# A change to a kernel

A Trainium2 kernel in raw Bass for eight cores. Each change is traced through the code before it is run; then its result is given, and at the end why.

## The inputs

From the reference program:

~~~python
kernel_name = 'mk_prb_d1_jaxref_1024_0112c8'
def setup_inputs(seed: int = 0):
    np.random.seed(seed)
    _w = jnp.asarray
    def _L0_attn_setup():
        import jax, jax.numpy as jnp
        import numpy as np
        B, T = (4, 2048)
        D_MODEL = 1024
        N_HEADS = 8
        HEAD_DIM = 256
        KV_LRANK = 64
        def _orthogonalize_per_head(w):
            chunks = w.reshape(N_HEADS, HEAD_DIM, D_MODEL)
            def ns(m):
                A = m @ m.T
                Bm = 1.5 * jnp.eye(HEAD_DIM, dtype=m.dtype) - 0.5 * A
                return Bm @ m
            return jax.vmap(ns)(chunks).reshape(w.shape)
        key = jax.random.key(seed)
        ks = jax.random.split(key, 6)
        def lin(k, out_dim, in_dim):
            bound = 1.0 / np.sqrt(in_dim)
            return jax.random.uniform(k, (out_dim, in_dim), jnp.float32, -bound, bound)
        Wq = _orthogonalize_per_head(lin(ks[0], N_HEADS * HEAD_DIM, D_MODEL))
        return {'x': jax.random.normal(ks[1], (B, T, D_MODEL), jnp.float32), 'Wq': Wq, 'Wkv_down': lin(ks[2], KV_LRANK, D_MODEL), 'Wk_up': lin(ks[3], N_HEADS * HEAD_DIM, KV_LRANK), 'Wv_up': lin(ks[4], N_HEADS * HEAD_DIM, KV_LRANK), 'Wo': lin(ks[5], D_MODEL, N_HEADS * HEAD_DIM)}
    _L0_attn_in = _L0_attn_setup()
    def _L0_ffn_setup():
        import jax, jax.numpy as jnp
        import numpy as np
        BLOCK = 16
        _GRID = jnp.array([0.0, 0.5, 1.0, 1.5, 2.0, 3.0, 4.0, 6.0], dtype=jnp.float32)
        _MID = jnp.array([0.25, 0.75, 1.25, 1.75, 2.5, 3.5, 5.0], dtype=jnp.float32)
        def fp4_quant_dequant(x):
            shape = x.shape
            xb = x.reshape(shape[:-1] + (shape[-1] // BLOCK, BLOCK))
            scale = jnp.max(jnp.abs(xb), axis=-1, keepdims=True) / 6.0
            scale = jnp.maximum(scale, jnp.float32(1e-12))
            xn = xb / scale
            idx = jnp.searchsorted(_MID, jnp.abs(xn))
            q = _GRID[idx] * jnp.sign(xn) * scale
            return q.reshape(shape)
        def fp4_linear(x, w):
            xq = fp4_quant_dequant(x)
            wq = fp4_quant_dequant(w)
            return jnp.einsum('bsk,nk->bsn', xq, wq)
        key = jax.random.key(seed)
        k1, k2, k3, k4 = jax.random.split(key, 4)
        H, I = (1024, 2816)
        x = jax.random.normal(k1, (4, 4096, H), dtype=jnp.float32)
        w_gate = jax.random.normal(k2, (I, H), dtype=jnp.float32) * 0.02
        w_up = jax.random.normal(k3, (I, H), dtype=jnp.float32) * 0.02
        w_down = jax.random.normal(k4, (H, I), dtype=jnp.float32) * 0.02
        return {'x': x, 'w_gate': w_gate, 'w_up': w_up, 'w_down': w_down}
    _L0_ffn_in = _L0_ffn_setup()
    _d = {
        "L0_attn_x": _L0_attn_in["x"],
        "L0_attn_Wq": _L0_attn_in["Wq"],
        "L0_attn_Wkv_down": _L0_attn_in["Wkv_down"],
        "L0_attn_Wk_up": _L0_attn_in["Wk_up"],
        "L0_attn_Wv_up": _L0_attn_in["Wv_up"],
        "L0_attn_Wo": _L0_attn_in["Wo"],
        "L0_ffn_w_gate": _L0_ffn_in["w_gate"],
        "L0_ffn_w_up": _L0_ffn_in["w_up"],
        "L0_ffn_w_down": _L0_ffn_in["w_down"],
    }
    _x0 = _d["L0_attn_x"]
    _d["L0_attn_x"] = jax.random.normal(jax.random.fold_in(jax.random.key(seed), 1), (4, 4096, 1024), dtype=_x0.dtype)
    del _x0
    return _d
~~~

## The kernel

This version passes the check below. Parts that the changes do not touch are left out, as marked.

~~~python
import numpy as np
import contextlib
import concourse.bass as bass
import concourse.mybir as mybir
from concourse.bass_utils import run_bass_kernel_spmd
F32 = mybir.dt.float32
BF16 = mybir.dt.bfloat16
AF = mybir.ActivationFunctionType
ALU = mybir.AluOpType
AX = mybir.AxisListType
D = 1024
TC = 2048
# ... lines 13 to 15 left out
LR = 64
IF = 2816
KC = D // 128
SCALE = 1.0 / 16.0
BOUND2 = (SCALE * 1.02) ** 2
GRID = 2.0 ** 19
SIX = 6.0 * GRID
KADD = 12.5 * 2.0 ** 38
# ... lines 24 to 46 stand in the diff
    if _i >= 1 and _i + 1 < 16:
        UNITS.append(("x", ORD[_i + 1], 0, D))
    UNITS += [("h", _i, c0, cl) for c0, cl in HGR]
NU = len(UNITS)
UNIT_OF = {u[:3]: k for k, u in enumerate(UNITS)}
EVENTS = [(it, c) for it in range(16) for c in range(32)]
NE = len(EVENTS)
def mains_before(job):
    return sum({"K": 1, "Q": 1, "W": 2}.get(b[0], 0) for b in JOBS[:JOBS.index(job)])
def norms_before(job):
    return sum(1 for b in JOBS[:JOBS.index(job)] if b[0] in "KQ")
# ... lines 58 to 67 stand in the diff
    return k == NU - 1 or (UNITS[k][:1] == ("h",) and UNITS[k][2] == HGR[2][0] and UNITS[k + 1][0] == "h")
class Count:
    def __init__(self):
        self.n = 0
# ... lines 72 to 74 left out
def build_program():
    nc = bass.Bass("TRN2", target_bir_lowering=False, dynamic_dma_scratch_size=8192)
    x_tok = nc.dram_tensor("x_tok", [16, 128, 2, D], F32, kind="ExternalInput").ap()
    Wq = nc.dram_tensor("Wq", [8, 128, 2, D], F32, kind="ExternalInput").ap()
    WkvT2 = nc.dram_tensor("WkvT2", [128, KC * 2 * LR], F32, kind="ExternalInput").ap()
    Wku = nc.dram_tensor("Wku", [128, 16 * LR], F32, kind="ExternalInput").ap()
    Wvu = nc.dram_tensor("Wvu", [128, 16 * LR], F32, kind="ExternalInput").ap()
    WoT = nc.dram_tensor("WoT", [4, 128, 4, D], F32, kind="ExternalInput").ap()
    Wg = nc.dram_tensor("Wg", [IF, D], F32, kind="ExternalInput").ap()
    Wu = nc.dram_tensor("Wu", [IF, D], F32, kind="ExternalInput").ap()
    Wd = nc.dram_tensor("Wd", [D, IF], F32, kind="ExternalInput").ap()
    constD = nc.dram_tensor("constD", [128, 168], F32, kind="ExternalInput").ap()
    o_out = nc.dram_tensor("o_out", [TC, D], F32, kind="ExternalOutput").ap()
    xq_scr = nc.dram_tensor("xq_scr", [TC, D], BF16, kind="Internal").ap()
    sums_scr = nc.dram_tensor("sums_scr", [16, 1024], F32, kind="Internal").ap()
    rcp_scr = nc.dram_tensor("rcp_scr", [16, 1024], F32, kind="Internal").ap()
    es = contextlib.ExitStack()
    def sem(name):
        return es.enter_context(nc.semaphore(name))
    def sems(name, n):
        return [sem(f"{name}{i}") for i in range(n)]
    def at(name, shape, dt, off):
        return nc.alloc_sbuf_tensor_at(name, shape, dt, offset=off)
# ... lines 98 to 102 left out
    xr = [at(f"xr{i}", [128, 2, D], F32, R0 + 65536 + 8192 * i if i < 3 else R1 + 8192 * (i - 3)) for i in range(7)]
    WdT = at("WdT", [128, 22, D], BF16, R1)
    WoB = at("WoB", [128, 16, D], BF16, R1)
    Wku_b = at("Wku_b", [128, 16 * LR], BF16, R1 + 32768)
    Wvu_b = at("Wvu_b", [128, 16, LR], BF16, R1 + 32768)
    Wab = at("Wab", [128, 4, KC, 128], BF16, R1 + 34816)
    Wkv_b = at("Wkv_b", [128, KC * 128], BF16, R1 + 43008)
    R2 = R1 + 45056
    latT2 = at("latT2", [128, TB], BF16, R2)
    latN = at("latN", [128, 32 * 128], BF16, R2 + 8192)
    hqT = [at(f"hqT{i}", [128, 22, 128], BF16, R2 + 5632 * i) for i in range(2)]
    gs = [at(f"gs{i}", [128, 512], F32, R2 + 11264 + 2048 * i) for i in range(2)]
    R3 = R2 + 16640
# ... lines 116 to 122 stand in the diff
    P = [at(f"P{i}", [128, D], BF16, R4 + 18432 + 2048 * i) for i in range(4)]
    xnb = [at(f"xnb{i}", [128, D], BF16, R4 + 18432 + 2048 * i) for i in range(4)]
    xo = [at(f"xo{i}", [128, D], F32, R4 + 18432 + 4096 * i) for i in range(2)]
    sraw = at("sraw", [128, 512], F32, R4 + 26624)
    hqo = wqo + [at("hqo2", [128, D], BF16, R4 + 28672)]
    st = [at(f"st{i}", [128, 2, 2, 6], F32, R4 + 26624 + 96 * i) for i in range(2)]
# ... lines 129 to 135 stand in the diff
    bs = at("bs", [128, 1], F32, R4 + 27360)
    diag = at("diag", [128, 8], F32, R4 + 27392)
    rbc = at("rbc", [128, 512], F32, R4 + 28672)
    sq = [at(f"sq{i}", [128, 512], BF16, R4 + 28672 + 1024 * i) for i in range(2)]
    xqT = [at(f"xqT{i}", [128, KC, 128], BF16, R4 + (30720, 26624)[i]) for i in range(2)]
    const = at("const", [128, 168], F32, R4 + 30720)
    ident = at("ident", [128, 128], BF16, R4 + 31392)
    sel = at("sel", [128, 32], BF16, R4 + 31648)
# ... lines 144 to 150 stand in the diff
    bm2 = at("bm2", [128, 64, 2], F32, R5 + 320)
    bmgs = [at(f"bmg{i}", [128, 64], F32, (R5 + 832, R5 + 1088, R5 + 1536)[i]) for i in range(3)]
    rcp = at("rcp", [128, 64], F32, R2 + 16384)
    rs = at("rs", [128, 2, 8], F32, R5 + 1344)
    rrs = at("rrs", [128, 2, 8], F32, R5 + 1408)
    ps = es.enter_context(nc.psum_tensor("ps", [128, 8, 512], F32))
    psT = ps.bitcast(BF16)
    d_const, d_wkv, d_wku, d_wvu = [sem(n) for n in ("d_const", "d_wkv", "d_wku", "d_wvu")]
    d_x = sems("d_x", 7)
    d_xl, d_sl = sem("d_xl"), sem("d_sl")
    d_latn = sems("d_latn", 8)
    s_cast, s_wcast, s_qmax, s_kmax = [sem(n) for n in ("cast", "wcast", "qmax", "kmax")]
    d_woj = sems("d_woj", 4)
    d_win = sems("d_win", 3)
# ... lines 165 to 172 left out
    s_main, s_mainev, s_wab, s_wabev, s_sq, s_nrm = [
        sem(n) for n in ("main", "mainev", "wab", "wabev", "sq", "nrm")]
    s_b2, s_bs, s_diag, s_bb, s_negb = [sem(n) for n in ("b2", "bs", "diag", "bb", "negb")]
    s_sco, s_exp, s_av, s_sev, s_rec, s_ctx, s_vo, s_voev = [
        sem(n) for n in ("sco", "exp", "av", "sev", "rec", "ctx", "vo", "voev")]
    s_dv, s_w, s_mp, s_ma, s_q, s_f, s_xn = [sem(n) for n in ("dv", "w", "mp", "ma", "q", "f", "xn")]
    s_gu, s_sil, s_h, s_dn, s_out = [sem(n) for n in ("gu", "sil", "h", "dn", "out")]
    def tokens(t):
        return x_tok[t // 2, :, t % 2, :]
    def pair_landed(p):
        m = LOAD_OF[("x", p)]
        return d_x[m % 7], 16 * (m // 7 + 1)
    def unit_rows(k):
        kind, i, c0, cl = UNITS[k]
        if kind == "x":
            return tokens(i)
        return {"g": Wg, "u": Wu, "d": Wd}[kind][i * 128:(i + 1) * 128, c0:c0 + cl]
    def out_of(k):
        if k < KF:
            return wqo[k % 2], d_qo[k % 2], 16 * (k // 2)
        return hqo[(k - KF) % 3], d_ho[(k - KF) % 3], 16 * ((k - KF) // 3)
# ... lines 194 to 196 left out
    with nc.Block() as blk:
        @blk.sync
        def _(e):
            def load_part(m):
                kind, i = LOADS[m]
                if m >= 7:
                    before, b = LOADS[m - 7]
                    if before == "w":
# ... lines 205 to 212 stand in the diff
                    e.dma_start(out=xr[m % 7][:, :, :], in_=x_tok[i]).then_inc(d_x[m % 7], 16)
                else:
                    e.dma_start(out=xr[m % 7][:, 0, :], in_=tokens(30)).then_inc(d_x[m % 7], 16)
                    e.dma_start(out=xr[m % 7][:, 1, :], in_=tokens(31)).then_inc(d_xl, 16)
            def load(k):
                if k > 2:
                    e.wait_ge(s_q, k - 2)
                e.dma_start(out=win[k % 3][:, 0:UNITS[k][3]], in_=unit_rows(k)).then_inc(d_win[k % 3], 16)
            def put(k):
                kind, i, c0, cl = UNITS[k]
                e.wait_ge(s_f, k + 1)
                buf, done, _ = out_of(k)
                if kind == "x":
                    e.dma_start(out=xq_scr[i * 128:(i + 1) * 128, :], in_=buf[:, :]).then_inc(done, 16)
                    return
                if kind == "g":
                    dst = WgT[:, :, i * 128:(i + 1) * 128]
                elif kind == "u":
                    dst = WuT[:, :, i * 128:(i + 1) * 128]
                elif kind == "d":
                    dst = WdT[:, c0 // 128:(c0 + cl) // 128, i * 128:(i + 1) * 128]
                else:
                    dst = hqT[i % 2][:, c0 // 128:(c0 + cl) // 128, :]
                e.dma_start(out=dst, in_=buf[:, 0:cl], transpose=True).then_inc(done, 16)
            def lat_transpose(c):
                e.wait_ge(s_mainev, mains_before(f"K{KLAST[c]}") + 1)
                e.dma_start(out=latN[:, c * 512:(c + 1) * 512].rearrange("p (k m) -> p k m", m=128)[:, :, 64:128],
                            in_=latT2[0:64, c * 512:(c + 1) * 512], transpose=True).then_inc(d_latn[c], 16)
            def load_xqT(i):
                t = ORD[i]
                _, done, before = out_of(UNIT_OF[("x", t, 0)])
                e.wait_ge(done, before + 16)
                e.dma_start(out=xqT[i % 2][:, :, :], in_=xq_scr[t * 128:(t + 1) * 128, :], transpose=True).then_inc(d_xqT[i % 2], 16)
            e.dma_start(out=const[:], in_=constD).then_inc(d_const, 16)
            for m in range(len(LOADS)):
                load_part(m)
# ... lines 249 to 273 stand in the diff
                put(k)
            e.wait_ge(d_sum, 32 * 16)
            load_xqT(1)
            e.wait_ge(s_av, 512)
            for k in range(KF, NU):
                kind, i, c0, _ = UNITS[k]
                if kind == "h" and c0 == 0 and i >= 2:
                    e.wait_ge(s_dn, i - 1)
# ... lines 282 to 290 stand in the diff
        @blk.gpsimd
        def _(e):
            e.memset(powr[:, 0:2], -0.5).then_inc(s_prep, 1)
            e.memset(powr[:, 2:4], 0.5).then_inc(s_prep, 1)
# ... lines 295 to 298 left out
            def rescale(k):
                F = UNITS[k][3]
# ... lines 301 to 305 left out
                e.tensor_tensor(out=dst[:, 0:F].rearrange("p (b w) -> p b w", w=16),
                                in0=Mb[k % 2][:, 0:F].rearrange("p (b w) -> p b w", w=16),
                                in1=bmg(k)[:, 0:NB].unsqueeze(2).broadcast_to([128, NB, 16]),
                                op=ALU.mult).then_inc(s_f, 1)
            def normal(k, src):
                c = UNITS[k][1]
                e.tensor_scalar(out=win[k % 3][:, :], in0=src, scalar1=nmr[:, c:c + 1], scalar2=rstd[:, c:c + 1],
                                op0=ALU.add, op1=ALU.mult).then_inc(s_xn, 1)
            e.wait_ge(s_prep, 6)
            def inverse_deviation(n, c0, cl):
                c = slice(c0, c0 + cl)
                e.wait_ge(s_mv, n + 1)
                e.tensor_scalar(out=sd[:, c], in0=mv[:, c, 1], scalar1=1e-5, scalar2=1.0, op0=ALU.add,
                                op1=ALU.mult).then_inc(s_sd, 1)
                e.tensor_scalar(out=nmr[:, c], in0=mv[:, c, 0], scalar1=-1.0, scalar2=1.0, op0=ALU.mult,
                                op1=ALU.mult).then_inc(s_nm, 1)
                e.wait_ge(s_sd, n + 1)
                e.tensor_tensor(out=rstd[:, c], in0=sd[:, c], in1=powr[:, 0:cl], op=ALU.pow).then_inc(s_rs, 1)
                e.wait_ge(s_nm, n + 1)
                e.wait_ge(s_rs, n + 1)
            def apply(t):
                if t >= 4:
                    e.wait_ge(s_tr, t - 3)
# ... lines 329 to 351 stand in the diff
            e.wait_ge(s_b2, 1)
            e.tensor_tensor(out=bs[:, :], in0=b2[:, :], in1=powr[:, 2:3], op=ALU.pow).then_inc(s_bs, 1)
            e.wait_ge(s_main, N_MAIN)
            e.dma_start(out=Wvu_b[:].rearrange("p c l -> p (c l)"), in_=Wvu).then_inc(d_wvu, 16)
# ... lines 356 to 373 left out
                    e.wait_ge(s_ctx, it)
                e.dma_start(out=rbc[0:64, :], in_=rcp_scr[it:it + 1, 0:512].broadcast_to([64, 512])).then_inc(d_rbc, 16)
                e.dma_start(out=rbc[64:128, :], in_=rcp_scr[it:it + 1, 512:1024].broadcast_to([64, 512])).then_inc(d_rbc, 16)
# ... lines 377 to 383 stand in the diff
                for step, k in enumerate(att_units(it)):
                    if it >= 1 and step == 0:
# ... lines 386 to 391 stand in the diff
                    if it >= 1 and step == 1:
                        inverse_spread(it - 1)
            sums_out(15)
# ... lines 395 to 398 left out
            def load_xo(i):
                if i >= 2:
                    e.wait_ge(d_st[i % 2], 16 * (i // 2))
                e.dma_start(out=xo[i % 2][:, :], in_=tokens(ORD[i])).then_inc(d_xo[i % 2], 16)
            def store(i):
                t = ORD[i]
# ... lines 405 to 408 left out
            for k in (KF - 2, KF - 1):
                e.wait_ge(out_of(k)[1], out_of(k)[2] + 16)
            for k in range(KF, NU):
                kind, i, c0, _ = UNITS[k]
                if k == KF + 2:
                    e.wait_ge(s_ctx, 16)
                if not at_once(k):
                    e.wait_ge(s_w, k + 2)
                rescale(k)
                if kind == "h" and c0 == 0 and i >= 2:
                    store(i - 2)
                if kind == "h" and c0 == HGR[1][0] and i >= 2:
                    load_xo(i)
                if kind == "h" and c0 == 0 and k + 3 < NU and UNITS[k + 3][0] == "x":
                    e.wait_ge(d_win[k % 3], 16 * (loads_before(k + 3) + 1))
                    normal(k + 3, win[k % 3][:, :])
            store(14)
            e.wait_ge(s_out, 16)
            e.dma_start(out=o_out[ORD[15] * 128:(ORD[15] + 1) * 128, 0:512], in_=xo[1][:, 0:512]).then_inc(d_st[1], 16)
# ... lines 428 to 430 left out
        def _(e):
# ... lines 432 to 440 left out
            def norm(job):
                r = norms_before(job)
                e.wait_ge(s_sq, r + 1)
                if job[0] == "K":
                    ci = int(job[1:])
                    if 2 <= ci < 8:
                        e.wait_ge(s_kmax, ci - 1)
                    c0, cl = KCH[ci]
                    s0 = c0 % 512
                    e.matmul(ps[:, KBANK[ci], s0:s0 + cl], selk[:, :], sq[r % 2][:, 0:cl],
                             start=True, stop=True).then_inc(s_nrm, 1)
                else:
                    j, g = int(job[1]), QGROUP_OF[job]
                    if g >= 2:
                        e.wait_ge(s_qmax, g - 1)
                    e.matmul(ps[32 * j:32 * j + 32, 4 + g % 2, :], sel[:, :], sq[r % 2][:, :],
                             start=True, stop=True).then_inc(s_nrm, 1)
            def main(job, w, c0, cl):
                n = mains_before(job)
                if n >= 2:
                    e.wait_ge(s_mainev, n - 1)
                for kc in range(KC):
                    mm = e.matmul(ps[:, n % 2, 0:cl], w(kc), xnT[:, kc, c0:c0 + cl],
                                  start=(kc == 0), stop=(kc == KC - 1))
# ... lines 465 to 470 stand in the diff
                        e.wait_ge(s_mainev, n + half - 1)
                    for kc in range(4 * half, 4 * half + 4):
                        for a in range(2):
                            m0 = (kc % 4) * 128 + a * 64
# ... lines 475 to 495 stand in the diff
                    wab(job)
                if job[0] == "Q":
                    j, qc = int(job[1]), int(job[2])
                    e.wait_ge(s_mainev, mains_before(f"W{j}") + 2)
                    e.wait_ge(s_trev, 4 * qc + 4)
                    main(job, lambda kc: Wab[:, j, kc, :], 512 * qc, 512)
# ... lines 502 to 505 left out
            def scores(ev):
                it, c = EVENTS[ev]
                qc, j = it // 4, it % 4
                for a in range(2):
                    r = slice(64 * a, 64 * a + 64)
                    mm = e.matmul(ps[:, 2 * (ev % 2) + a, :], latT2[r, c * 128:(c + 1) * 128],
                                  qT[r, j, qc * 512:(qc + 1) * 512], start=True, stop=True)
                mm.then_inc(s_sco, 1)
            def wvo(it, n, m):
                j, b = VO_AT[it], 4 + 2 * ((it + 1) % 2)
                if n == 0 and m == 0:
                    e.wait_ge(d_wvu, 16)
                    e.wait_ge(d_woj[j], 16)
                    e.wait_ge(s_ctx, it)
                for h in range(2):
                    hc = (2 * j + h) * 2 + m
                    mm = e.matmul(ps[h * 64:(h + 1) * 64, b + n, :], Wvu_b[:, hc, :],
                                  WoB[:, hc, n * 512:(n + 1) * 512], start=(m == 0), stop=(m == 1))
                if n == 1 and m == 1:
                    mm.then_inc(s_vo, 1)
            def context(ev):
# ... lines 527 to 529 left out
                if c == 0 and it - 1 in VO_AT:
                    e.wait_ge(s_voev, VO_AT[it - 1] + 1)
# ... lines 532 to 534 left out
                for n, w0 in enumerate((c * 128 + 64, c * 128)):
                    for a in range(2):
                        mm = e.matmul(ps[64 * a:64 * a + 64, b + n, :], latN[:, w0:w0 + 64],
# ... lines 538 to 543 left out
            e.matmul(ps[:, 6, 0:8], ones[:, :], diag[:, :], start=True, stop=True).then_inc(s_bb, 1)
            for ev in range(2, NE + 2):
                e.wait_ge(s_exp, ev - 1)
                if ev < NE:
# ... lines 548 to 555 stand in the diff
                    cg = 6 * t + ci
                    if cg == 2:
                        e.wait_ge(s_ctx, 15)
# ... lines 559 to 561 left out
                    for kc in range(KC):
                        e.matmul(ps[:, b, 0:cl], xqT[t % 2][:, kc, :], WgT[:, kc, c0:c0 + cl],
                                 start=(kc == 0), stop=(kc == KC - 1))
                    for kc in range(KC):
                        mm = e.matmul(ps[:, b + 1, 0:cl], xqT[t % 2][:, kc, :], WuT[:, kc, c0:c0 + cl],
                                      start=(kc == 0), stop=(kc == KC - 1))
                    mm.then_inc(s_gu, 1)
            def down(i):
                t = ORD[i]
# ... lines 571 to 574 left out
                for j in range(4):
                    for n in range(2):
                        e.matmul(ps[:, 6 + n, :], qT[:, j, t * 128:(t + 1) * 128],
                                 Wvo[:, j, n * 512:(n + 1) * 512], start=(j == 0), stop=False)
                for c in range(22):
                    if c in (0, 8, 16):
                        _, done, before = out_of(UNIT_OF[("h", i, c * 128)])
                        e.wait_ge(done, before + 16)
                    for n in range(2):
                        mm = e.matmul(ps[:, 6 + n, :], hqT[i % 2][:, c, :],
                                      WdT[:, c, n * 512:(n + 1) * 512], start=False, stop=(c == 21))
                mm.then_inc(s_dn, 1)
            def last_down():
                t = ORD[15]
                e.wait_ge(s_h, 94)
                for j in range(4):
                    for n in range(2):
                        e.matmul(ps[:, n, :], qT[:, j, t * 128:(t + 1) * 128],
# ... lines 593 to 602 left out
                for n in range(2):
                    for c in range(16, 22):
                        mm = e.matmul(ps[:, n, :], hqT[1][:, c, :], WdT[:, c, n * 512:(n + 1) * 512],
# ... lines 606 to 609 left out
            for t in range(16):
                gate_up(t)
                if t == 1:
                    for k in (KF - 2, KF - 1):
# ... lines 614 to 618 left out
        def _(e):
            e.preload_act_table(AF.Exp)
            def evict_t(p):
                for t in (2 * p, 2 * p + 1):
                    e.wait_ge(s_tr, t + 1)
                    e.activation(out=xnT[:, :, t * 128:(t + 1) * 128],
                                 in_=psT[:, 2 + t % 2, :].rearrange("p (c n) -> p c n", c=KC),
                                 func=AF.Identity).then_inc(s_trev, 1)
            def evict_main(job, dst, cl):
                n, r = mains_before(job), norms_before(job)
                src = ps[:, n % 2, 0:cl]
                e.wait_ge(s_main, n + 1)
# ... lines 631 to 633 left out
                e.activation(out=dst, in_=src, func=AF.Identity).then_inc(s_mainev, 1)
            def evict_wab(job):
                n, j = mains_before(job), int(job[1])
                for half in range(2):
# ... lines 638 to 668 stand in the diff
                    j, qc = int(job[1]), int(job[2])
                    evict_main(job, qT[:, j, qc * 512:(qc + 1) * 512], 512)
            e.wait_ge(s_negb, 1)
            for ev in range(NE):
                src = ps[:, 2 * (ev % 2):2 * (ev % 2) + 2, :]
# ... lines 674 to 682 left out
            def silu(i, g):
                for ci in (2 * g, 2 * g + 1):
                    cg, cl = 6 * i + ci, HCH[ci][1]
                    e.wait_ge(s_gu, cg + 1)
                    if cg >= 2:
                        e.wait_ge(s_h, cg - 1)
                    e.activation(out=gs[cg % 2][:, 0:cl], in_=ps[:, 2 * (cg % 3), 0:cl], func=AF.Silu).then_inc(s_sil, 1)
            for i in range(16):
                k1 = UNIT_OF[("h", i, 0)]
                if UNITS[k1 - 1][0] == "x":
# ... lines 693 to 700 left out
        def _(v):
            dv = Count()
            def blocks(k):
                F = UNITS[k][3]
                return win[k % 3][:, 0:F].rearrange("p (b w) -> p b w", w=16)
            def block_max(k):
                NB = UNITS[k][3] // 16
                v.tensor_reduce(out=bm2[:, 0:NB, 0], in_=blocks(k), axis=AX.X, op=ALU.max,
                                apply_absolute_value=True).then_inc(s_dv, 1)
                if k >= 3:
                    v.wait_ge(s_f, k - 2)
                v.wait_ge(s_dv, dv.up())
                v.tensor_reduce(out=bmg(k)[:, 0:NB], in_=bm2[:, 0:NB, :], axis=AX.X, op=ALU.max).then_inc(s_dv, 1)
                v.wait_ge(s_dv, dv.up())
                v.reciprocal(rcp[:, 0:NB], bmg(k)[:, 0:NB]).then_inc(s_dv, 1)
                return dv.up()
            def to_unit(k, ready):
                NB = UNITS[k][3] // 16
                v.wait_ge(s_dv, ready)
                v.scalar_tensor_tensor(out=blocks(k), in0=blocks(k), scalar=-SHRINK * SIX,
                                       in1=rcp[:, 0:NB].unsqueeze(2).broadcast_to([128, NB, 16]),
# ... lines 722 to 731 stand in the diff
            def to_grid_down(k, up):
                F = UNITS[k][3]
                v.wait_ge(s_dv, up)
                v.scalar_tensor_tensor(out=Mb[k % 2][:, 0:F], in0=Mb[k % 2][:, 0:F], scalar=KADD,
                                       in1=win[k % 3][:, 0:F], op0=ALU.add, op1=ALU.subtract).then_inc(s_q, 1)
            def to_grid(k):
                to_grid_down(k, to_grid_up(k))
            def from_grid(k):
                F = UNITS[k][3]
                NB = F // 16
                dst, done, before = out_of(k)
                v.wait_ge(s_q, k + 1)
                if before:
                    v.wait_ge(done, before)
                v.scalar_tensor_tensor(out=dst[:, 0:F].rearrange("p (b w) -> p b w", w=16),
                                       in0=Mb[k % 2][:, 0:F].rearrange("p (b w) -> p b w", w=16),
                                       scalar=1.0 if UNITS[k][0] == "x" else 1.0 / (SIX * SIX),
                                       in1=bmg(k)[:, 0:NB].unsqueeze(2).broadcast_to([128, NB, 16]),
                                       op0=ALU.mult, op1=ALU.mult).then_inc(s_f, 1)
            def key_norms(c):
                v.wait_ge(s_nrm, norms_of(f"K{KLAST[c]}"))
                v.tensor_reduce(out=km[:, c:c + 1], in_=ps[:, 6 + c % 2, :], axis=AX.X, op=ALU.max).then_inc(s_kmax, 1)
            def query_norms(g):
                v.wait_ge(s_nrm, norms_of(QGROUPS[g][-1]))
                v.tensor_reduce(out=qm[:, g:g + 1], in_=ps[:, 4 + g % 2, :], axis=AX.X, op=ALU.max).then_inc(s_qmax, 1)
            def statistics(n, p, tiles):
                for a in tiles:
                    for hf in range(2):
                        v.bn_stats(out=st[n % 2][:, a, hf, :],
                                   in_=xr[LOAD_OF[("x", p)] % 7][:, a, hf * 512:(hf + 1) * 512]).then_inc(s_dv, 1)
# ... lines 762 to 767 left out
            def pair(p):
                v.wait_ge(*pair_landed(p))
                v.wait_ge(s_dv, dv.n)
# ... lines 771 to 786 stand in the diff
            v.tensor_copy(out=sel[:, :], in_=const[:, 136:168]).then_inc(s_con, 1)
            v.memset(ps[:, 4, :], 0.0).then_inc(s_con, 1)
# ... lines 789 to 821 stand in the diff
            statistics(15, 15, (0,))
# ... lines 823 to 836 stand in the diff
            v.wait_ge(s_dv, dv.up())
            v.tensor_scalar(out=b2[:, :], in0=qmx[:, :], scalar1=kmx[:, 0:1], scalar2=BOUND2,
                            op0=ALU.mult, op1=ALU.mult).then_inc(s_b2, 1)
            v.wait_ge(s_bs, 1)
            v.tensor_scalar(out=diag[:, :], in0=const[:, 0:8], scalar1=bs[:, 0:1], scalar2=-1.0,
                            op0=ALU.mult, op1=ALU.mult).then_inc(s_diag, 1)
            v.wait_ge(s_bb, 1)
            v.tensor_reduce(out=negB[:, :], in_=ps[:, 6, 0:8].rearrange("p (j a) -> p j a", a=2), axis=AX.X,
                            op=ALU.min).then_inc(s_negb, 1)
            def sums_evict(it):
# ... lines 847 to 849 left out
                v.tensor_copy(out=sraw[:, :], in_=ps[:, 5 + 2 * (it % 2), :]).then_inc(s_sev, 1)
# ... lines 851 to 853 left out
            def context_evict(it):
                qc, j = it // 4, it % 4
                v.wait_ge(d_rbc, 32 * (it + 1))
                v.tensor_tensor(out=qT[:, j, qc * 512:(qc + 1) * 512], in0=ps[:, 4 + 2 * (it % 2), :], in1=rbc[:, :],
                                op=ALU.mult).then_inc(s_ctx, 1)
# ... lines 859 to 884 stand in the diff
            from_grid(KF - 1)
            sums_evict(15)
            def add(i):
                v.wait_ge(s_dn, i + 1)
                v.wait_ge(d_xo[i % 2], 16 * (i // 2 + 1))
                v.tensor_tensor(out=xo[i % 2][:, :].rearrange("p (c n) -> p c n", c=2),
                                in0=xo[i % 2][:, :].rearrange("p (c n) -> p c n", c=2), in1=ps[:, 6:8, :],
                                op=ALU.add).then_inc(s_out, 1)
            for k in range(KF, NU):
                kind, i, g0, _ = UNITS[k]
                if kind == "x":
                    v.wait_ge(s_xn, tokens_upto(k))
                else:
                    for ci in (g0 // 512, g0 // 512 + 1):
                        cg = 6 * i + ci
                        c0, cl = HCH[ci]
                        v.wait_ge(s_sil, cg + 1)
                        v.tensor_tensor(out=win[k % 3][:, c0 - g0:c0 - g0 + cl], in0=gs[cg % 2][:, 0:cl],
                                        in1=ps[:, 2 * (cg % 3) + 1, 0:cl], op=ALU.mult).then_inc(s_h, 1)
                    v.wait_ge(s_h, 6 * i + g0 // 512 + 2)
                inverted = block_max(k)
                if k > KF and not at_once(k - 1):
                    to_grid(k - 1)
                to_unit(k, inverted)
                if k == KF:
                    recip(15)
                if k == KF + 1:
                    context_evict(15)
                if kind == "h" and g0 == 0 and i >= 2:
                    add(i - 2)
                if at_once(k):
                    to_grid(k)
            add(14)
            v.wait_ge(d_xo[1], 16 * 8)
            for n in range(2):
                v.wait_ge(s_dn, 16 + n)
                v.tensor_tensor(out=xo[1][:, n * 512:(n + 1) * 512], in0=xo[1][:, n * 512:(n + 1) * 512],
                                in1=ps[:, n, :], op=ALU.add).then_inc(s_out, 1)
# ... lines 923 to 965 left out
~~~

## The check

Each version is built for the chip and then run in the instruction-level simulator with its race detector on. The run must end, and the outputs must be finite and agree with the reference within bounds. A version can fail by a data race, a semaphore race, a deadlock, NaN or inf, wrong values, a read of memory that it has not written, or a refusal by the build. The simulator fills memory that was never written with NaN and refuses most reads of bytes that still belong to an earlier tile.

## Change 1, to the kernel above

~~~diff
--- before.py
+++ after.py
@@ -24,23 +24,23 @@
 SHRINK = 1.0 - 2.0 ** -22
 HCH = [(0, 512), (512, 512), (1024, 512), (1536, 512), (2048, 512), (2560, 256)]
 HGR = [(0, 1024), (1024, 1024), (2048, 768)]
-ORD = [0, 2, 1, 3, 4, 5, 6, 7, 8, 9, 10, 11, 12, 13, 14, 15]
-VO_AT = {3: 0, 4: 1, 5: 2, 6: 3}
+ORD = [0, 1, 2, 3, 4, 5, 6, 7, 8, 9, 10, 11, 12, 13, 14, 15]
+VO_AT = {4: 0, 5: 1, 6: 2, 7: 3}
 LOADS = [("x", 0), ("x", 1), ("w", 0), ("w", 1), ("x", 2), ("x", 3), ("w", 2), ("w", 3), ("x", 4), ("x", 5),
          ("w", 4), ("w", 5), ("x", 6), ("x", 7), ("w", 6), ("w", 7)] + [("x", p) for p in range(8, 16)]
 LOAD_OF = {v: m for m, v in enumerate(LOADS)}
-JOBS = """T0 T1 K0 C0 C1 W0 Q00 T2 T3 K1 Q01 C2 C3 W1 Q10 Q11 T4 T5 K2 W2 Q02 Q20 Q12 Q21 T6 Q22 T7 W3 K3 Q03
-          T8 Q30 Q13 T9 Q31 Q23 T10 K4 Q32 T11 Q33 T12 K5 T13 T14 K6 K7 T15 K8""".split()
+JOBS = """T0 T1 K0 W0 Q00 T2 T3 K1 Q01 W1 Q10 Q11 T4 T5 K2 Q02 Q12 W2 Q20 Q21 T6 Q22 T7 K3 Q03 T8 Q13 W3
+          Q30 T9 Q31 Q23 T10 K4 Q32 T11 Q33 T12 K5 T13 T14 K6 K7 T15 K8""".split()
 KCH = [(512 * c, 512) for c in range(7)] + [(3584, 256), (3840, 256)]
 KBANK = [6, 7, 6, 7, 6, 7, 6, 7, 7]
 KLAST = [0, 1, 2, 3, 4, 5, 6, 8]
-QGROUPS = [["Q00"], ["Q01", "Q10"], ["Q11", "Q02", "Q20"], ["Q12", "Q21"], ["Q22", "Q03", "Q30"],
-           ["Q13", "Q31", "Q23"], ["Q32"], ["Q33"]]
+QGROUPS = [["Q00"], ["Q01", "Q10"], ["Q11", "Q02"], ["Q12", "Q20"], ["Q21"], ["Q22", "Q03", "Q13", "Q30"],
+           ["Q31", "Q23"], ["Q32"], ["Q33"]]
 QGROUP_OF = {q: g for g, qs in enumerate(QGROUPS) for q in qs}
-UNITS = [("x", t, 0, D) for t in ORD[:2]]
-KA = len(UNITS)
-UNITS += [("g", i, 0, D) for i in range(22)] + [("u", i, 0, D) for i in range(22)]
+UNITS = [("g", i, 0, D) for i in range(22)] + [("u", i, 0, D) for i in range(22)]
 K_GU = len(UNITS)
+UNITS += [("x", t, 0, D) for t in ORD[:2]]
+K_D = len(UNITS)
 UNITS += [("d", i, c0, cl) for i in range(8) for c0, cl in HGR]
 KF = len(UNITS)
 for _i in range(16):
@@ -58,10 +58,9 @@
 def norms_of(job):
     return norms_before(job) + 1
 def att_units(it):
-    n = KF - KA
-    return range(KA + n * it // 16, KA + n * (it + 1) // 16)
+    return range(KF * it // 16, KF * (it + 1) // 16)
 def loads_before(k):
-    return sum(1 for m in range(k % 3, k, 3) if m >= KA and UNITS[m][0] != "h")
+    return sum(1 for m in range(k % 3, k, 3) if UNITS[m][0] != "h")
 def tokens_upto(k):
     return sum(1 for m in range(k + 1) if UNITS[m][0] == "x")
 def at_once(k):
@@ -116,7 +115,7 @@
     qT = at("qT", [128, 4, TC], BF16, R3)
     Wvo = at("Wvo", [128, 4, D], BF16, R3 + 16384)
     R4 = R3 + 26624
-    Wq_b = at("Wq_b", [128, 4, D], BF16, R3 + 16384)
+    Wq_b = [at("Wq_b0", [128, 4, D], BF16, R3 + 16384), at("Wq_b1", [128, 4, D], BF16, R3 + 59392 + 1472)]
     win = [at(f"win{i}", [128, D], F32, R4 + 4096 * i) for i in range(3)]
     Mb = [at("Mb0", [128, D], BF16, R4 + 12288), at("Mb1", [128, D], BF16, R3 + 24576)]
     wqo = [at(f"wqo{i}", [128, D], BF16, R4 + 14336 + 2048 * i) for i in range(2)]
@@ -129,7 +128,7 @@
     mv = at("mv", [128, 32, 2], F32, R4 + 26816)
     sd = at("sd", [128, 32], F32, R4 + 27072)
     km = at("km", [128, 8], F32, R4 + 27200)
-    qm = at("qm", [128, 8], F32, R4 + 27232)
+    qm = at("qm", [128, 9], F32, R4 + 27424)
     kmx = at("kmx", [128, 1], F32, R4 + 27264)
     qmx = at("qmx", [128, 1], F32, R4 + 27296)
     b2 = at("b2", [128, 1], F32, R4 + 27328)
@@ -144,7 +143,7 @@
     selk = at("selk", [128, 128], BF16, R4 + 31712)
     ones = at("ones", [128, 128], F32, R4 + 31968)
     R5 = R4 + 32768
-    powr = at("powr", [128, 4], F32, R5 + 1504)
+    powr = at("powr", [128, 4], F32, R5)
     negB = at("negB", [128, 4], F32, R5 + 32)
     rstd = at("rstd", [128, 32], F32, R5 + 64)
     nmr = at("nmr", [128, 32], F32, R5 + 192)
@@ -205,8 +204,6 @@
                         e.wait_ge(s_cast, b + 1)
                     else:
                         e.wait_ge(s_apply, 2 * b + 2)
-                        if b < KA:
-                            e.wait_ge(s_xn, b + 1)
                 if kind == "w":
                     e.dma_start(out=xr[m % 7][:, :, :], in_=Wq[i]).then_inc(d_x[m % 7], 16)
                 elif i < 15:
@@ -249,25 +246,21 @@
                 if m == 1:
                     e.dma_start(out=win[1][:, :], in_=WkvT2).then_inc(d_wkv, 16)
                     e.dma_start(out=win[2][:, :], in_=Wku).then_inc(d_wku, 16)
-                if m == 13:
-                    put(0)
-                if m == 15:
-                    put(1)
+                if m == 18:
                     lat_transpose(0)
-                if m == 18:
+                if m == 19:
                     lat_transpose(1)
-                if m == 21:
-                    lat_transpose(2)
             e.wait_ge(s_wcast, 2)
-            for k in range(KA, KA + 3):
+            for k in range(3):
                 load(k)
-            for c in range(3, 8):
+            for c in range(2, 8):
                 lat_transpose(c)
-            for k in range(KA, KF):
-                if k == KA:
+            for k in range(KF):
+                if k == 0:
                     e.wait_ge(s_main, N_MAIN)
-                if k == UNIT_OF[("d", 0, 0)]:
+                if k == K_D:
                     e.wait_ge(s_vo, 4)
+                if k == K_D + 2:
                     load_xqT(0)
                 if k + 3 < KF:
                     load(k + 3)
@@ -282,9 +275,9 @@
                 if kind == "h" and c0 == 0 and k + 3 < NU and UNITS[k + 3][0] == "x":
                     load(k + 3)
                 put(k)
-                if kind == "h" and c0 == 0 and 1 <= i < 15:
-                    e.wait_ge(s_gu, 6 * i)
-                    load_xqT(i + 1)
+                if kind == "x":
+                    e.wait_ge(s_gu, 6 * (ORD.index(i) - 1))
+                    load_xqT(ORD.index(i))
             e.wait_ge(s_out, 17)
             e.dma_start(out=o_out[ORD[15] * 128:(ORD[15] + 1) * 128, 512:1024], in_=xo[1][:, 512:1024]).then_inc(d_sl, 16)
             e.wait_ge(d_sl, 16)
@@ -329,23 +322,10 @@
                 e.tensor_scalar(out=xnb[t % 4][:, :], in0=xr[LOAD_OF[("x", t // 2)] % 7][:, t % 2, :],
                                 scalar1=nmr[:, t:t + 1], scalar2=rstd[:, t:t + 1], op0=ALU.add,
                                 op1=ALU.mult).then_inc(s_apply, 1)
-            def cast(h):
-                m = LOAD_OF[("w", h)]
-                e.wait_ge(d_x[m % 7], 16 * (m // 7 + 1))
-                e.wait_ge(s_main, mains_before(f"W{h // 2 - 1}") + 2)
-                e.tensor_scalar(out=Wq_b[:, 2 * (h % 2):2 * (h % 2) + 2, :], in0=xr[m % 7][:, :, :], scalar1=1.0,
-                                scalar2=1.0, op0=ALU.mult, op1=ALU.mult).then_inc(s_cast, 1)
             for p in range(15):
                 inverse_deviation(p, 2 * p, 2)
                 apply(2 * p)
                 apply(2 * p + 1)
-                if p < KA:
-                    if p == 1:
-                        e.wait_ge(s_wcast, 1)
-                    normal(p, xr[LOAD_OF[("x", p)] % 7][:, 0, :])
-                if p in (5, 7):
-                    cast(p - 1)
-                    cast(p)
             for t in (30, 31):
                 inverse_deviation(t - 15, t, 1)
                 apply(t)
@@ -377,7 +357,8 @@
             def square(k):
                 cl = UNITS[k][3]
                 e.wait_ge(s_w, k + 1)
-                e.wait_ge(s_f, k - 1)
+                if k >= 2:
+                    e.wait_ge(s_f, k - 1)
                 e.tensor_tensor(out=Mb[k % 2][:, 0:cl], in0=win[k % 3][:, 0:cl], in1=win[k % 3][:, 0:cl],
                                 op=ALU.mult).then_inc(s_mp, 1)
             for it in range(16):
@@ -386,6 +367,9 @@
                         sums_out(it - 1)
                     if it >= 1 and step == 1:
                         inverse_out(it - 1)
+                    if UNITS[k][0] == "x":
+                        e.wait_ge(d_win[k % 3], 16 * (loads_before(k) + 1))
+                        normal(k, win[k % 3][:, :])
                     square(k)
                     if it >= 1 and step == 0:
                         sums_spread(it - 1)
@@ -465,6 +449,8 @@
                 mm.then_inc(s_main, 1)
             def wab(job):
                 n, j = mains_before(job), int(job[1])
+                if j == 0:
+                    e.wait_ge(s_wcast, 2)
                 e.wait_ge(s_cast, 2 * j + 2)
                 for half in range(2):
                     if n + half >= 2:
@@ -475,21 +461,20 @@
                             for c in range(2):
                                 hc = 4 * j + 2 * a + c
                                 mm = e.matmul(ps[:, (n + half) % 2, m0:m0 + 64],
-                                              Wq_b[:, 2 * a + c, kc * 128:(kc + 1) * 128], Wku_b[:, hc * 64:hc * 64 + 64],
+                                              Wq_b[j % 2][:, 2 * a + c, kc * 128:(kc + 1) * 128], Wku_b[:, hc * 64:hc * 64 + 64],
                                               start=(c == 0), stop=(c == 1))
                     mm.then_inc(s_main, 1)
             e.wait_ge(s_prep, 6)
             e.wait_ge(s_con, 4)
-            e.wait_ge(s_wcast, 2)
             last = None
             for job in JOBS:
-                if job[0] == "C":
-                    continue
                 if job[0] == "T":
                     transposes(int(job[1:]))
                 if job[0] == "K":
                     ci = int(job[1:])
                     c0, cl = KCH[ci]
+                    if ci == 0:
+                        e.wait_ge(s_wcast, 1)
                     e.wait_ge(s_trev, (c0 + cl) // 128)
                     main(job, lambda kc: Wkv_b[:, kc * 128:(kc + 1) * 128], c0, cl)
                 if job[0] == "W":
@@ -548,8 +533,8 @@
                     scores(ev)
                 context(ev - 2)
                 it, c = EVENTS[ev - 2]
-                if it in VO_AT and 21 <= c < 25:
-                    wvo(it, (c - 21) // 2, (c - 21) % 2)
+                if it in VO_AT and 27 <= c < 31:
+                    wvo(it, (c - 27) // 2, (c - 27) % 2)
             def gate_up(t):
                 e.wait_ge(d_xqT[t % 2], 16 * (t // 2 + 1))
                 for ci, (c0, cl) in enumerate(HCH):
@@ -638,31 +623,23 @@
                     e.wait_ge(s_main, n + half + 1)
                     e.activation(out=Wab[:, j, 4 * half:4 * half + 4, :].rearrange("p k m -> p (k m)"),
                                  in_=ps[:, (n + half) % 2, :], func=AF.Identity).then_inc(s_mainev, 1)
-            def cast(h):
-                m = LOAD_OF[("w", h)]
-                e.wait_ge(d_x[m % 7], 16 * (m // 7 + 1))
-                if h >= 2:
-                    e.wait_ge(s_main, mains_before(f"W{h // 2 - 1}") + 2)
-                e.activation(out=Wq_b[:, 2 * (h % 2):2 * (h % 2) + 2, :], in_=xr[m % 7][:, :, :],
-                             func=AF.Identity).then_inc(s_cast, 1)
             def square(k):
                 cl = UNITS[k][3]
                 e.wait_ge(s_w, k + 1)
                 if k >= 2:
                     e.wait_ge(s_f, k - 1)
                 e.activation(out=Mb[k % 2][:, 0:cl], in_=win[k % 3][:, 0:cl], func=AF.Square).then_inc(s_ma, 1)
-            e.wait_ge(d_wkv, 16)
-            e.activation(out=Wkv_b[:, :], in_=win[1][:, :], func=AF.Identity).then_inc(s_wcast, 1)
-            e.wait_ge(d_wku, 16)
-            e.activation(out=Wku_b[:, :], in_=win[2][:, :], func=AF.Identity).then_inc(s_wcast, 1)
             for job in JOBS:
                 if job[0] == "T":
                     evict_t(int(job[1:]))
+                if job == "T1":
+                    e.wait_ge(d_wkv, 16)
+                    e.activation(out=Wkv_b[:, :], in_=win[1][:, :], func=AF.Identity).then_inc(s_wcast, 1)
+                    e.wait_ge(d_wku, 16)
+                    e.activation(out=Wku_b[:, :], in_=win[2][:, :], func=AF.Identity).then_inc(s_wcast, 1)
                 if job[0] == "K":
                     c0, cl = KCH[int(job[1:])]
                     evict_main(job, latT2[:, c0:c0 + cl], cl)
-                if job[0] == "C":
-                    cast(int(job[1:]))
                 if job[0] == "W":
                     evict_wab(job)
                 if job[0] == "Q":
@@ -722,10 +699,10 @@
                                        op0=ALU.mult, op1=ALU.mult).then_inc(s_w, 1)
             def to_grid_up(k):
                 F = UNITS[k][3]
-                if KA <= k < KF:
-                    v.wait_ge(s_mp, k - KA + 1)
+                if k < KF:
+                    v.wait_ge(s_mp, k + 1)
                 else:
-                    v.wait_ge(s_ma, k + 1 if k < KA else KA + k - KF + 1)
+                    v.wait_ge(s_ma, k - KF + 1)
                 v.scalar_tensor_tensor(out=win[k % 3][:, 0:F], in0=Mb[k % 2][:, 0:F], scalar=KADD,
                                        in1=win[k % 3][:, 0:F], op0=ALU.add, op1=ALU.add).then_inc(s_dv, 1)
                 return dv.up()
@@ -771,16 +748,13 @@
                 if p >= 2:
                     v.wait_ge(s_mv, p - 1)
                 statistics(p, p, (0, 1))
-            def token_unit(k):
-                v.wait_ge(s_xn, k + 1)
-                to_unit(k, block_max(k))
-                if k >= 2:
-                    v.wait_ge(s_f, k - 1)
-                v.wait_ge(s_w, k + 1)
-                v.tensor_tensor(out=Mb[k % 2][:, :], in0=win[k % 3][:, :], in1=win[k % 3][:, :],
-                                op=ALU.mult).then_inc(s_ma, 1)
-                to_grid(k)
-                from_grid(k)
+            def cast(j):
+                for h in (2 * j, 2 * j + 1):
+                    m = LOAD_OF[("w", h)]
+                    v.wait_ge(d_x[m % 7], 16 * (m // 7 + 1))
+                    if j >= 2:
+                        v.wait_ge(s_main, mains_before(f"W{j - 2}") + 2)
+                    v.tensor_copy(out=Wq_b[j % 2][:, 2 * (h % 2):2 * (h % 2) + 2, :], in_=xr[m % 7][:, :, :]).then_inc(s_cast, 1)
             v.wait_ge(s_prep, 6)
             v.wait_ge(d_const, 16)
             v.tensor_copy(out=ident[:, :], in_=const[:, 8:136]).then_inc(s_con, 1)
@@ -789,33 +763,35 @@
             v.memset(ps[:, 5, :], 0.0).then_inc(s_con, 1)
             pair(0)
             pair(1)
-            token_unit(0)
+            cast(0)
             pair(2)
             pair(3)
             key_norms(0)
-            token_unit(1)
+            cast(1)
+            pair(4)
             query_norms(0)
-            pair(4)
             pair(5)
             key_norms(1)
+            cast(2)
             pair(6)
             query_norms(1)
             pair(7)
+            query_norms(2)
+            cast(3)
+            pair(8)
             key_norms(2)
-            pair(8)
-            query_norms(2)
             pair(9)
             query_norms(3)
             pair(10)
+            query_norms(4)
+            pair(11)
             key_norms(3)
-            pair(11)
-            query_norms(4)
             pair(12)
             query_norms(5)
             pair(13)
+            query_norms(6)
+            pair(14)
             key_norms(4)
-            pair(14)
-            query_norms(6)
             v.wait_ge(*pair_landed(15))
             v.wait_ge(s_dv, dv.n)
             v.wait_ge(s_mv, 14)
@@ -823,14 +799,15 @@
             v.wait_ge(d_xl, 16)
             v.wait_ge(s_mv, 15)
             statistics(16, 15, (1,))
+            query_norms(7)
             key_norms(5)
-            query_norms(7)
+            query_norms(8)
             key_norms(6)
-            v.wait_ge(d_win[KA % 3], 16 * (loads_before(KA) + 1))
-            to_unit(KA, block_max(KA))
+            v.wait_ge(d_win[0], 16)
+            to_unit(0, block_max(0))
             key_norms(7)
             v.wait_ge(s_kmax, 8)
-            v.wait_ge(s_qmax, 8)
+            v.wait_ge(s_qmax, len(QGROUPS))
             v.tensor_reduce(out=kmx[:, :], in_=km[:, :], axis=AX.X, op=ALU.max).then_inc(s_dv, 1)
             dv.up()
             v.tensor_reduce(out=qmx[:, :], in_=qm[:, :], axis=AX.X, op=ALU.max).then_inc(s_dv, 1)
@@ -859,26 +836,28 @@
             def wvo_evict(j):
                 v.wait_ge(s_vo, j + 1)
                 v.tensor_copy(out=Wvo[:, j, :].rearrange("p (c n) -> p c n", c=2),
-                              in_=ps[:, 4 + 2 * (j % 2):6 + 2 * (j % 2), :]).then_inc(s_voev, 1)
+                              in_=ps[:, 6 - 2 * (j % 2):8 - 2 * (j % 2), :]).then_inc(s_voev, 1)
             for it in range(16):
                 for step, k in enumerate(att_units(it)):
-                    if k == KA:
+                    if it - 1 in VO_AT and step == 0:
+                        wvo_evict(VO_AT[it - 1])
+                    if k == 0:
                         continue
+                    if UNITS[k][0] == "x":
+                        v.wait_ge(s_xn, tokens_upto(k))
                     v.wait_ge(d_win[k % 3], 16 * (loads_before(k) + 1))
                     inverted = block_max(k)
                     up = to_grid_up(k - 1)
-                    if k - 2 >= KA:
+                    if k >= 2:
                         from_grid(k - 2)
                     to_grid_down(k - 1, up)
                     if it >= 1 and step == 0:
                         sums_evict(it - 1)
                     if it >= 1 and step == 1:
                         recip(it - 1)
+                    if it >= 1 and step == 3:
+                        context_evict(it - 1)
                     to_unit(k, inverted)
-                    if it >= 1 and step == 2:
-                        context_evict(it - 1)
-                    if step == 3 and it in VO_AT:
-                        wvo_evict(VO_AT[it])
             up = to_grid_up(KF - 1)
             from_grid(KF - 2)
             to_grid_down(KF - 1, up)
~~~

### Trace

1. Hunks in order.
 - Schedule: ORD is the identity, VO_AT moves to {4..7}, JOBS loses C jobs, QGROUPS has nine groups, KA disappears, UNITS starts with g/u and places x units 0 and 1 at 44 and 45.
 - att_units and loads_before: recounted over KF.
 - Wq_b becomes two buffers. qm grows to 9 columns at R4+27424. powr moves to R5.
 - Sync: s_xn wait gone from load_part; put(0)/put(1) gone; lat_transpose points and load_xqT points move.
 - GpSimd: cast and the early normal removed; square guarded; normal added in the attention loop.
 - PE: s_wcast waits moved into K0 and W0; wvo at c 27..30.
 - ACT: casts removed, Wkv/Wku casts after T1.
 - DVE: token_unit replaced by cast(j); norm order changed; wvo_evict moved to step 0 of the next it with banks swapped; context_evict at step 3; s_xn wait added.

2. Bytes. diag ends at R4+27424 and qm takes 27424..27460, below rbc at 28672. powr takes R5..R5+16, below negB at R5+32. Wq_b1 starts at R3+59392+1472 = R5+1472, just after rrs (1408+64), and ends at R5+9664. It covers bmgs[2] at R5+1536. That buffer serves a late unit; unit 0 uses another if bmg(k) cycles by three (definition left out). DVE key_norms after W3 already imply that PE finished reading Wq_b1.

3. Space. xnT's visible neighbours put R1 at R0+90112 (xr[2] ends there). R2 = R0+135168, R3 = R0+151808, R5 = R0+211200, end R0+220864. 224 KiB minus the 8192 scratch is 221184. Whether the end fits depends on R0; R0's line is left out.

4. Is every query group legal? Job order is Q00, Q01, Q10, Q11, Q02, Q12, Q20, Q21, Q22, Q03, Q13, Q30, Q31, Q23, Q32, Q33. Groups follow it, and no group repeats a j, so rows `32 * j:32 * j + 32` stay distinct; group 5 has j = 2,0,1,3. Old rows in a bank are real norms, harmless in a maximum. Each W precedes its Qs.

5. Can the prologue stall? cast(0) needs m=2,3, unconditional. cast(1) needs m=7, waiting s_apply 2; pair(4) needs m=8, s_apply 4; pair(5) needs m=9, s_cast 1. cast(2) needs m=10, s_cast 2, and m=11, s_apply 6. cast(3) needs m=14, s_cast 4, and m=15, s_apply 10 (pair 4, already done). Later m=17,18,21,22 need s_cast 5..8, all done after cast(3). Group 5's norm waits s_qmax 4, reached by query_norms(3), earlier than query_norms(5); group 8 waits 7, reached by query_norms(6). K4's norm waits s_kmax 3, from key_norms(2). No cycle appears in the printed order.

6. Moved weight casts: K0 waits s_wcast 1 and W0 waits 2; ACT casts right after T1's evictions and before K0's. Loads 0..2 into win follow `e.wait_ge(s_wcast, 2)`. Ordered.

7. wvo banks: it=4 gives b = 4+2*(5%2) = 6, j=0, and wvo_evict(0) reads `6 - 2*0` = 6..8. it=5 gives 4, and j=1 reads 4..6. They agree. wvo waits s_ctx it, so the earlier context in that pair is evicted. PE context of it+1 waits s_voev, incremented at DVE step 0 before anything waiting on that context.

8. att_units counts: KF = 44+2+24 = 70. it=0 is 0..3; it=1 is 4..7; it=2 is 8..12; it=15 is 65..69. Every iteration has at least four units, so step 3 exists.

9. Where do the x units fall? 70*10//16 = 43 and 70*11//16 = 48, so it=10 is 43, 44, 45, 46, 47. Unit 44 (x) is step 1, unit 45 step 2.

10. GpSimd at it=10, step 1: in order, `inverse_out(it - 1)` = inverse_out(9), then `normal(44, win[2])`, which increments s_xn, then square(44). d_win[2] needs 16*(14+1) = 240; the load does not depend on s_xn, only on s_q 42.

11. DVE at it=10, step 1, k=44: `v.wait_ge(s_xn, tokens_upto(k))` with tokens_upto(44) = 1 comes first. Then block_max(44), to_grid_up(43), from_grid(42), to_grid_down(43), and only then `recip(it - 1)` = recip(9).

12. Could s_xn already be 1? The only increment printed is in normal(), and its prologue calls are deleted. Units 0..43 are g and u, so normal(44) is the first call. s_xn stands at 0 when DVE arrives.

13. Does inverse_out(9) need recip(9)? The bodies of inverse_out and recip are left out. The data flow is printed: rbc is loaded from rcp_scr row `it`, context_evict multiplies by it, and rs/rrs, rcp_scr and s_rec serve that route. Sending the inverse out before recip has made it would be wrong already in the passing version, where inverse_out came only at step 1 alongside recip. So inverse_out(9) has to wait for recip(9). In the old loop this closed, because DVE ran recip before the to_unit that square awaited and no attention unit needed s_xn.

14. The cycle: DVE waits s_xn 1 from normal(44); GpSimd reaches normal(44) only past inverse_out(9); that waits for recip(9), which DVE issues after the s_xn wait. GpSimd and DVE each follow program order; the Trainium skill gives ScalarE/VectorE/GpSimdE queues as strict FIFO. No other engine can increment s_xn.

15. Other places: load_xqT(0) at k=46 waits d_qo[0] ≥ 352+16, after put(44) is issued; xqT[0] overwrites const/ident/ones long after their last use. These are sound but come after the stall. In the FFN loop, kind "x" loads follow the h put, without the recip ordering.

16. Weighing: banks, bytes and prologue hold as far as printed. The cycle in step 14 is independent of timing and is met at it=10, before any output is stored. The unseen wait inside inverse_out is the only inference. The forecast is that the run stops with DVE and GpSimd waiting on each other.

Verdict before the run: it deadlocks (chance of passing: 6 in 100).

### Result

The version deadlocked.

~~~text
DeadlockException: Deadlock detected!
simulate(): machine quiescent with 5 timeline(s) still parked — deadlock:
  Core 0: DVE waits for PL, PL waits for DVE.
  Core 0: DVE is stuck at I-11789 (EventSemaphore, just before kernel.py:685): xn (Sem181) is 0 and must be >= 1. PL I-1113 (TensorScalarPtr, kernel.py:305) would add 1, but comes 3 instructions after I-1110, where PL is stuck; 15 more instructions would add to it.
  Core 0: PL is stuck at I-1110 (EventSemaphore, just before kernel.py:349): rec (Sem171) is 9 and must be >= 10. DVE I-11805 (Reciprocal, kernel.py:830) would add 1, but comes 16 instructions after I-11789, where DVE is stuck; 6 more instructions would add to it.
  Core 0: ACT is stuck at I-9851 (EventSemaphore, just before kernel.py:657): sco (Sem167) is 355 and must be >= 356. PE I-4946 (Matmult, kernel.py:496) would add 1, but comes 7 instructions after I-4939, where PE is stuck; 156 more instructions would add to it.
  Core 0: PE is stuck at I-4939 (EventSemaphore, just before kernel.py:522): ctx (Sem172) is 9 and must be >= 10. DVE I-11840 (TensorTensor, kernel.py:834) would add 1, but comes 51 instructions after I-11789, where DVE is stuck; 6 more instructions would add to it.
  Core 0: SP is stuck at I-359 (EventSemaphore, just before kernel.py:233): f (Sem180) is 42 and must be >= 43. PL I-1271 (TensorTensor, kernel.py:299) would add 1, but comes 161 instructions after I-1110, where PL is stuck; 89 more instructions would add to it.
~~~

## Trying a fix

Step 14 found this cycle: DVE is stuck with xn at 0, needing 1 from normal(44), while PL, in inverse_out(9), is stuck with rec at 9, needing 10 from recip(9). PL must issue normal before inverse_out; the ACT, PE and SP stalls follow.

~~~diff
--- before.py
+++ after.py
@@ -366,9 +366,9 @@
                     if it >= 1 and step == 0:
                         sums_out(it - 1)
-                    if it >= 1 and step == 1:
-                        inverse_out(it - 1)
                     if UNITS[k][0] == "x":
                         e.wait_ge(d_win[k % 3], 16 * (loads_before(k) + 1))
                         normal(k, win[k % 3][:, :])
+                    if it >= 1 and step == 1:
+                        inverse_out(it - 1)
                     square(k)
                     if it >= 1 and step == 0:
~~~

normal(44) now needs only its load, which waits for s_q 42, already reached. DVE can then pass to recip(9) and release inverse_out(9). Unit 45 falls in step 2, where square(44) and inverse_spread(9) need only earlier DVE work. No count or byte changes. What remains is the part after iteration 10, never run so far: load_xqT over the constants, the moved FFN loads of xqT, and bounds on the values. Their printed waits look ordered. Chance of passing: 85 in 100.

The patched version passed the check.

The run confirms that the cycle at `it` = 10 is gone and that the moved FFN loads of `xqT` are ordered; nothing ran on a chip. This is a cure: `inverse_out(9)` merely starts behind `normal(44)`. "PL must issue normal before inverse_out" is too strong: DVE could run `recip(9)` ahead of its `s_xn` wait. `square(44)` and `inverse_spread(9)` do not stand in step 2, as the try says: PL issues both in step 1, ahead of `normal(45)`. `square(44)` waits for `to_unit(44)`, which DVE reaches before it waits for unit 45's `s_xn`. What `inverse_spread(9)` needs was guessed from left-out lines.

## Why change 1 failed

The deciding rule comes from the code and the message: each queue holds what stands behind an unmet wait. In the passing kernel the first two x units ran in the prologue, where `normal(p, ...)` stood ahead of the attention loop, so no attention unit waited on `s_xn`. The Trainium skill's page on debugging hangs lists an unsatisfiable set of semaphore waits as a cause, so a chip would hang too (not run).

The trace in hindsight. The forecast before the first run was right. Steps 10 to 14 decided it.

Step 1 is false in "loads_before: recounted over KF": it only drops the `m >= KA` test. Step 15 is false in "load_xqT(0) at k=46": `K_D` is 46 and the call stands under `k == K_D + 2`, so k = 48. It is false too in "kind "x" loads follow the h put": `load(k + 3)` comes before `put(k)`.

Step 13 inferred the wait inside `inverse_out` from left-out lines, and the message confirms it. Step 3 rested on the left-out values of R0 and R1, and step 2 on the left-out `bmg`; the patched version keeps both layouts and passed, so the buffers fit and the check found no clash between them.

To carry over. When work moves from a prologue into a loop where two engines already hand results back and forth, write out both engines' order for that one iteration, and check that neither waits for the new result ahead of a step that the other needs before it makes that result.
